# A change to a kernel

A Trainium2 kernel in raw Bass. Each change is traced through the code before it is run; then its result is given, and at the end why.

## The inputs

The reference program's inputs, by name, type and shape:

~~~text
x: float32 [16, 512, 256]
ctx_1024: float32 [16, 64, 256]
mask_SxS2_bk1: bool [512, 64]
L0_xattn_Wq: float32 [256, 256]
L0_xattn_Wk: float32 [256, 256]
L0_xattn_Wv: float32 [256, 256]
L0_xattn_wq_h: float32 [256, 16]
L0_xattn_bq_h: float32 [16]
L0_xattn_wk_h: float32 [256, 16]
L0_xattn_bk_h: float32 [16]
L0_xattn_wv_h: float32 [256, 16]
L0_xattn_bv_h: float32 [16]
L0_xattn_Wo: float32 [256, 256]
L0_ffn_w1: float32 [1024, 256]
L0_ffn_b1: float32 [1024]
L0_ffn_w2: float32 [256, 1024]
L0_ffn_b2: float32 [256]
~~~

## The kernel

This version passes the check below. Parts that the changes do not touch are left out, as marked.

~~~python
from contextlib import ExitStack
import concourse.bass as bass
from concourse import mybir
ALU = mybir.AluOpType
ACT = mybir.ActivationFunctionType
AX = mybir.AxisListType
F32 = mybir.dt.float32
F16 = mybir.dt.float16
BF16 = mybir.dt.bfloat16
U32 = mybir.dt.uint32
U8 = mybir.dt.uint8
P = 128
EPS = 1e-5
MASKED = -1000000000.0
X_SCALE = 2048.0
H_TOP = 2.0 ** 14
E_SCALE = 2.0 ** 15
MV_TOP = 2.0 ** 10
LEAST_BOUND = 1e-20
def xattn_ffn_kernel(nc, x, ctx_in, mask, Wq, Wk, Wv, wq_h, bq_h, wk_h, bk_h, wv_h, bv_h, Wo,
                     w1, b1, w2, b2, out):
    B, S, D = x.shape
    SK = ctx_in.shape[1]
    HD = wq_h.shape[1]
    H = w1.shape[0]
    T = S // P
    KD = D // P
    C = H // P
    Q = C // 2
    KT = B * SK // P
    HALF = 512
    NH = B * SK // HALF
    PAIRS = B // 2
    SCORE_SCALE = float(HD) ** -0.5
    V_AT = 32
# ... lines 36 to 38 left out
    with ExitStack() as stack:
        def sb(name, shape, dt=F32):
            return stack.enter_context(nc.sbuf_tensor(name, shape, dt))
        def sem(name):
            return stack.enter_context(nc.semaphore(name))
# ... lines 44 to 105 left out
        magnitudes = sb("magnitudes", [P, C * D], BF16)
        x_in = [sb(f"x_in{n}", [P, T, D]) for n in range(2)]
        x_res = [ctx_sb[:, n * T:(n + 1) * T, :] for n in range(2)]
        st_raw = [[sb(f"st_raw{n}{m}", [P, T, 6]) for m in range(2)] for n in range(2)]
# ... lines 110 to 124 left out
        eT = sb("eT", [P, 2, T, P], F16)
        x1 = [sb(f"x1{n}", [P, T, D]) for n in range(2)]
        x1b = [sb(f"x1b{n}", [P, T, D]) for n in range(2)]
        x_hi = [sb(f"x_hi{n}", [P, KD, S], F16) for n in range(2)]
# ... lines 129 to 132 left out
        psY = [stack.enter_context(nc.psum_tensor(f"psY{n}", [P, 2, 512], F32)) for n in range(2)]
        psZ = [stack.enter_context(nc.psum_tensor(f"psZ{n}", [P, 512], F32)) for n in range(2)]
        psW = [stack.enter_context(nc.psum_tensor(f"psW{n}", [P, 512], F32)) for n in range(2)]
        Y = [psY[n // 2][:, n % 2, :] for n in range(4)]
        Z = [ps[:, :] for ps in psZ]
        W = [ps[:, :] for ps in psW]
# ... lines 139 to 179 left out
        c_copied = sem("c_copied")
        V_copied = sem("V_copied")
        magnitudes1 = sem("magnitudes1")
        magnitudes2 = sem("magnitudes2")
# ... lines 184 to 233 left out
        def val(i, par, per, n):
            return i * (2 * per) + (per * par + n)
        def dma_val(i, par):
            return i * 16 + 16 * (par // 2 + 1)
        def wait(eng, s, v):
            if not isinstance(v, int) or v > 0:
                eng.wait_ge(s, v)
        def wait_apart(eng, s, v):
            if not isinstance(v, int) or v > 0:
                eng.wait_ge(s, v)
                eng.sem_inc(wait_carrier, 1)
        def has(i, par):
            return not isinstance(i, int) or 0 <= 2 * i + par < B
        def pipeline(eng, pair):
            pair(0)
            pair(1)
            with eng.Fori(2, PAIRS - 2) as i:
                pair(i)
            pair(PAIRS - 2)
            pair(PAIRS - 1)
            pair(PAIRS)
# ... lines 255 to 257 left out
        def _(sp):
            def rows(w):
                return w.rearrange("(k p) n -> p k n", p=P)
            def load_x(i, par):
                wait(sp, normed[0], val(i, par - 2, 1, 1))
                sp.dma_start(x_in[par % 2][:, :, :], x_v[i * 2 + par, :, :, :]) \
                  .then_inc(x_loaded[par % 2], 16)
            def load_res(i, par):
                wait(sp, x1_ready, val(i, par - 2, 1, 1))
                sp.dma_start(x_res[par % 2], x_v[i * 2 + par, :, :, :]) \
                  .then_inc(res_loaded[par % 2], 16)
            def store(i, par):
                wait(sp, out_ready, val(i, par, 1, 1))
                sp.dma_start(out_v[i * 2 + par, :, :, :], z_sb[par % 2][:, :, :]) \
                  .then_inc(out_stored[par % 2], 16)
            sp.dma_start(wk_sb[:, :, :], rows(Wk)).then_inc(loaded["wk"], 16)
            sp.dma_start(wq_sb[:, :, :], rows(Wq)).then_inc(loaded["wq"], 16)
            sp.dma_start(ctx_sb[:, :, :], ctx_in.rearrange("b t d -> (b t) d")
                         .rearrange("(n p) d -> p n d", p=P)).then_inc(loaded["ctx"], 16)
            sp.dma_start(wv_sb[:, :, :], rows(Wv)).then_inc(loaded["wv"], 16)
            load_x(0, 0)
            load_x(0, 1)
            sp.dma_start(wo_sb[:, :, :], rows(Wo)).then_inc(loaded["wo"], 16)
            sp.dma_start(b1_row[:, :], b1.rearrange("(c p) -> c p", p=P)).then_inc(loaded["b1"], 16)
            sp.dma_start(w1_sb[:, :, :], rows(w1)).then_inc(loaded["w1"], 16)
            sp.dma_start(mask_sb[:, :, :], mask.rearrange("(p j) t -> p j t", p=P)) \
              .then_inc(loaded["mask"], 16)
            sp.wait_ge(pe_ctxT, 4)
            load_res(0, 0)
            load_res(0, 1)
            sp.dma_start(w2_sb[:, :, :], rows(w2)).then_inc(loaded["w2"], 16)
            sp.dma_start(b2_bc[:, :], b2.rearrange("(a n) -> a n", a=1).to_broadcast([P, D])) \
              .then_inc(loaded["b2"], 16)
            load_x(0, 2)
            load_x(0, 3)
            def pair(i):
                for par in (2, 3):
                    if has(i, par):
                        load_res(i, par)
                for par in (4, 5):
                    if has(i, par):
                        load_x(i, par)
                if has(i, 0):
                    if has(i, -1):
                        store(i, -1)
                    store(i, 0)
                else:
                    for n in range(2):
                        sp.wait_ge((out_ready, out_half_ready)[n], (B, 1)[n])
                        sp.dma_start(out_v[B - 1, :, 2 * n:2 * n + 2, :],
                                     z_sb[(B - 1) % 2][:, 2 * n:2 * n + 2, :]) \
                          .then_inc(out_stored[(B - 1) % 2], 16)
            pipeline(sp, pair)
            for n, s in enumerate(out_stored):
                sp.wait_ge(s, 16 * (B // 2 + n))
        @block.gpsimd
        def _(pool):
# ... lines 315 to 329 left out
            pool.wait_ge(gaps_zeroed, 3)
            def norm(i, par, n, src):
                wait_apart(pool, stats[n], val(i, par, 1, 1))
                nc.gpsimd.tensor_scalar(vare[n][:, :], st[n][par % 2][:, :, 1], 1.0, EPS, ALU.mult, ALU.add) \
                    .then_inc(norm_steps[n], 1)
                nc.gpsimd.tensor_scalar(nmean[n][:, :], st[n][par % 2][:, :, 0], -1.0, 1.0, ALU.mult,
                                        ALU.mult).then_inc(norm_steps[n], 1)
                wait(pool, norm_steps[n], val(i, par, 4, 2))
                nc.gpsimd.tensor_tensor(rstd[n][:, :], vare[n][:, :], mhalf[:, :], ALU.pow) \
                    .then_inc(norm_steps[n], 1)
                wait(pool, norm_steps[n], val(i, par, 4, 3))
                nc.gpsimd.tensor_tensor(nmr[n][:, :], nmean[n][:, :], rstd[n][:, :], ALU.mult) \
                    .then_inc(norm_steps[n], 1)
                wait(pool, (x_turned, x1_turned)[n], val(i, par - 2, KD, KD))
                wait_apart(pool, norm_steps[n], val(i, par, 4, 4))
                for j in range(T):
                    last = nc.gpsimd.tensor_scalar(xh[n][par % 2][:, j, :], src[:, j, :],
                                                   rstd[n][:, j:j + 1], nmr[n][:, j:j + 1],
                                                   ALU.mult, ALU.add)
                last.then_inc(normed[n], 1)
# ... lines 350 to 355 left out
            def scale_sums(i, par):
                m = par % 2
                wait_apart(pool, e_summed, val(i, par, 1, 1))
                nc.gpsimd.tensor_scalar(esum_scaled[m][:, :], esum[m][:, :], mv_scale[:, 1:2], E_SCALE,
                                        ALU.mult, ALU.mult).then_inc(esum_used, 1)
            def add_b2(i, par):
                n = par % 2
                wait(pool, x1_ready, val(i, par, 1, 1))
                wait_apart(pool, out_ready, val(i, par - 2, 1, 1))
                for j in range(T):
                    last = nc.gpsimd.tensor_tensor(x1b[n][:, j, :], x1[n][:, j, :], b2_bc[:, :],
                                                   ALU.add)
                last.then_inc(x1b_ready, 1)
            def add_residual(i, par, tiles=range(T), scaled=2):
                n = par % 2
                wait(pool, x1b_ready, val(i, par, 1, 1))
                wait_apart(pool, z_scaled, val(i, par, 2, scaled))
                for j in tiles:
                    last = nc.gpsimd.tensor_tensor(z_sb[n][:, j, :], z_sb[n][:, j, :],
                                                   x1b[n][:, j, :], ALU.add)
                last.then_inc(out_ready, 1)
            norm(0, 0, 0, x_in[0])
            norm(0, 1, 0, x_in[1])
            shift(0, 0)
            shift(0, 1)
            scale_sums(0, 0)
            scale_sums(0, 1)
            norm(0, 0, 1, x1[0])
            norm(0, 2, 0, x_in[0])
            norm(0, 3, 0, x_in[1])
            norm(0, 1, 1, x1[1])
            pool.wait_ge(loaded["b2"], 16)
            add_b2(0, 0)
            def pair(i):
                if has(i, 2):
                    shift(i, 2)
                if has(i, 0):
                    if has(i, -1):
                        add_residual(i, -1)
                    if has(i, 2):
                        shift(i, 3)
                    add_b2(i, 1)
                    if has(i, 2):
                        scale_sums(i, 2)
                        scale_sums(i, 3)
                    if has(i, 4):
                        norm(i, 4, 0, x_in[0])
                        norm(i, 5, 0, x_in[1])
                    if has(i, 2):
                        norm(i, 2, 1, x1[0])
                    add_residual(i, 0)
                    if has(i, 2):
                        norm(i, 3, 1, x1[1])
                        add_b2(i, 2)
                else:
                    add_residual(i, -1, tiles=range(2), scaled=1)
            pipeline(pool, pair)
        @block.scalar
        def _(act):
            act.dma_start(kh_sb[:, :, :], wk_h.rearrange("(k p) h -> p k h", p=P)).then_inc(loaded["kq_heads"], 16)
            act.dma_start(qh_sb[:, :, :], wq_h.rearrange("(k p) h -> p k h", p=P)).then_inc(loaded["kq_heads"], 16)
            act.dma_start(vh_sb[:, :, :], wv_h.rearrange("(k p) h -> p k h", p=P)).then_inc(loaded["v_head"], 16)
            for dst, src in ((bk_col[:, :], bk_h), (bv_col[V_AT:, :], bv_h), (bq_col[:, :], bq_h)):
                act.dma_start(dst, src.rearrange("(p a) -> p a", a=1)).then_inc(loaded["biases"], 16)
            def copy_xT(i, par, banks):
                m = par % 2
                wait(act, scored, val(i, par - 2, 1, 1))
                for n, k in enumerate(reversed(range(KD))):
                    wait(act, x_turned, val(i, par, KD, n + 1))
                    nc.scalar.activation(xT_hi[m][:, k, :], banks[k], ACT.Copy,
                                         scale=X_SCALE).then_inc(xT_hi_copied, 1)
            def copy_x1T(i, par):
                m = par % 2
                for n, k in enumerate(reversed(range(KD))):
                    wait(act, x1_turned, val(i, par, KD, n + 1))
                    nc.scalar.activation(x_hi[m][:, k, :], W[k], ACT.Copy,
                                         scale=X_SCALE).then_inc(hi_copied, 1)
            def exp(i, par):
                m = par % 2
                wait(act, e_summed, val(i, par - 2, 1, 1))
                wait(act, e_split, val(i, par - 2, 1, 1))
                wait(act, sc_shifted, val(i, par, 1, 1))
                nc.scalar.activation(e_sb[m][:, :, :], sc[m][:, :, :], ACT.Exp).then_inc(exped, 1)
            def round_e(i, par):
                m = par % 2
                wait(act, e_turned, val(i, par - 2, 1, 1))
                wait(act, exped, val(i, par, 1, 1))
                nc.scalar.activation(e_hl[m][:, :, 0, :], e_sb[m][:, :, :], ACT.Copy,
                                     scale=E_SCALE).then_inc(e_hi_done, 1)
            def copy_eT(i):
                wait(act, attended, val(i, -1, 2, 2))
                wait(act, e_turned, val(i, 1, 1, 1))
                nc.scalar.activation(eT[:, :, :, :].rearrange("p b j t -> p (b j t)"),
                                     psW[0][:, :].bitcast(F16), ACT.Copy).then_inc(eT_copied, 1)
            def gelu(i, par, c):
                wait(act, y_ready, val(i, par, C, c + 1))
                y = psY[c // 2 % 2][:, c % 2, :]
                nc.scalar.activation(y, y, ACT.Gelu, bias=b1_col[:, c:c + 1],
                                     scale=alpha1x[:, c:c + 1]).then_inc(gelu_done, 1)
            def round_h(i, par, q):
                wait(act, z_added, val(i, par - 1, Q, q + 1))
                wait(act, gelu_done, val(i, par, C, 2 * q + 2))
                nc.scalar.activation(h_hi[q][:, :, :], psY[q % 2][:, :, :], ACT.Copy,
                                     scale=h_scale[:, :]).then_inc(h_hi_done, 1)
            def hidden(i, par, q):
                gelu(i, par, 2 * q)
                gelu(i, par, 2 * q + 1)
                round_h(i, par, q)
            def copy_V(n):
                act.wait_ge(pe_V, n + 1)
                nc.scalar.activation(V_hl[:, 2 * n:2 * n + 2, 0, :],
                                     V_bank[n].rearrange("p (b d) -> p b d", b=2),
                                     ACT.Copy, scale=mv_scale[:, 1:2]).then_inc(V_hi_copied, 1)
# ... lines 469 to 482 left out
            def copy_c(n):
                act.wait_ge(pe_c, n + 1)
                nc.scalar.activation(c_sb[:, n * HALF:(n + 1) * HALF], Y[n], ACT.Copy).then_inc(c_copied, 1)
# ... lines 486 to 522 left out
            round_e(0, 0)
            exp(0, 1)
            round_e(0, 1)
            copy_M(1)
            copy_c(1)
            copy_eT(0)
            signs_1()
            signs_2()
            row_sums_2()
            copy_x1T(0, 0)
            act.wait_ge(alpha1_ready, 1)
            act.wait_ge(b1_copied, 1)
            act.wait_ge(scales_ready, 1)
            def pair(i):
                first = isinstance(i, int) and i == 0
                second = isinstance(i, int) and i == 1
                if not has(i, 0):
                    return
                late = has(i, 2)
                hidden(i, 0, 0)
                if first:
                    copy_V(1)
                if late:
                    copy_xT(i, 2, W)
                if first:
                    copy_V(2)
                    copy_V(3)
                hidden(i, 0, 1)
                if late:
                    copy_xT(i, 3, W)
                hidden(i, 0, 2)
                copy_x1T(i, 1)
                if late:
                    exp(i, 2)
                    round_e(i, 2)
                    exp(i, 3)
                    round_e(i, 3)
                if first or second:
                    copy_V(4 + 2 * i)
                    copy_V(5 + 2 * i)
                hidden(i, 0, 3)
                if late:
                    copy_eT(i + 1)
                hidden(i, 1, 0)
                hidden(i, 1, 1)
                hidden(i, 1, 2)
                hidden(i, 1, 3)
                if late:
                    copy_x1T(i, 2)
            pipeline(act, pair)
        @block.vector
        def _(dve):
            def statistics(i, par, n, src):
                m = par % 2
                wait(dve, stats[n], val(i, par - 2, 1, 1))
                for j in range(T):
                    last = nc.vector.bn_stats(st_raw[n][m][:, j, :], src[:, j, :])
                last.then_inc(raw_stats[n], 1)
                wait(dve, normed[n], val(i, par - 2, 1, 1))
                wait_apart(dve, raw_stats[n], val(i, par, 1, 1))
                for j in range(T):
                    last = nc.vector.bn_aggr(st[n][m][:, j, :], st_raw[n][m][:, j, :])
                last.then_inc(stats[n], 1)
            def x_statistics(i, par):
                wait(dve, x_loaded[par % 2], dma_val(i, par))
                statistics(i, par, 0, x_in[par % 2])
            def split_xT(i, par, banks):
                m = par % 2
                for n, k in enumerate(reversed(range(KD))):
                    wait(dve, xT_hi_copied, val(i, par, KD, n + 1))
                    nc.vector.scalar_tensor_tensor(out=xT_lo[m][:, k, :], in0=banks[k], scalar=X_SCALE,
                                                   in1=xT_hi[m][:, k, :], op0=ALU.mult,
                                                   op1=ALU.subtract).then_inc(xT_copied, 1)
            def split_x1T(i, par):
                m = par % 2
                for n, k in enumerate(reversed(range(KD))):
                    wait(dve, hi_copied, val(i, par, KD, n + 1))
                    nc.vector.scalar_tensor_tensor(out=x_lo[m][:, k, :], in0=W[k], scalar=X_SCALE,
                                                   in1=x_hi[m][:, k, :], op0=ALU.mult,
                                                   op1=ALU.subtract).then_inc(lo_copied, 1)
            def scores(i, par, bank):
                m = par % 2
                wait(dve, scored, val(i, par, 1, 1))
                wait(dve, exped, val(i, par - 2, 1, 1))
                b0 = i * (2 * SK) + par * SK
                ps = bank.rearrange("p (j n t) -> p j n t", j=T, n=2)
                nc.vector.scalar_tensor_tensor(
                    out=sc[m][:, :, :], in0=ps[:, :, 0, :], scalar=score_unscale[:, :],
                    in1=c_sb[:, bass.ds(b0, SK)].unsqueeze(1).to_broadcast([P, T, SK]),
                    op0=ALU.mult, op1=ALU.add).then_inc(sc_steps, 1)
                wait(dve, sc_steps, val(i, par, 3, 1))
                nc.vector.scalar_tensor_tensor(
                    out=sc[m][:, :, :], in0=ps[:, :, 1, :], scalar=score_unscale[:, :],
                    in1=sc[m][:, :, :], op0=ALU.mult, op1=ALU.add).then_inc(sc_steps, 1)
                wait_apart(dve, sc_steps, val(i, par, 3, 2))
                nc.vector.copy_predicated(sc[m][:, :, :], mask_sb[:, :, :], masked_sb[:, :, :]) \
                    .then_inc(sc_steps, 1)
                wait(dve, sc_steps, val(i, par, 3, 3))
                nc.vector.tensor_reduce(nmax[m][:, :], sc[m][:, :, :], AX.X, ALU.max, negate=True) \
                    .then_inc(sc_maxed, 1)
            def split_e(i, par):
                m = par % 2
                wait(dve, e_hi_done, val(i, par, 1, 1))
                nc.vector.scalar_tensor_tensor(out=e_hl[m][:, :, 1, :], in0=e_sb[m][:, :, :],
                                               scalar=E_SCALE, in1=e_hl[m][:, :, 0, :],
                                               op0=ALU.mult, op1=ALU.subtract).then_inc(e_split, 1)
            def sum_e(i, par):
                m = par % 2
                wait(dve, exped, val(i, par, 1, 1))
                wait(dve, esum_used, val(i, par - 2, 1, 1))
                nc.vector.tensor_reduce(esum[m][:, :], e_sb[m][:, :, :], AX.X, ALU.add) \
                    .then_inc(e_summed, 1)
            def residual_and_statistics(i, par, banks):
                m = par % 2
                wait(dve, esum_used, val(i, par, 1, 1))
                nc.vector.reciprocal(einv[m][:, :], esum_scaled[m][:, :]).then_inc(einv_ready, 1)
                wait(dve, res_loaded[m], dma_val(i, par))
                wait(dve, x1b_ready, val(i, par - 2, 1, 1))
                wait(dve, einv_ready, val(i, par, 1, 1))
                for j in range(T):
                    if j % 2 == 0:
                        wait(dve, attended, val(i, par, 2, j // 2 + 1))
                    last = nc.vector.scalar_tensor_tensor(
                        out=x1[m][:, j, :], in0=banks[j // 2][:, (j % 2) * D:(j % 2 + 1) * D],
                        scalar=einv[m][:, j:j + 1], in1=x_res[m][:, j, :], op0=ALU.mult, op1=ALU.add)
                last.then_inc(x1_ready, 1)
                wait(dve, x1_ready, val(i, par, 1, 1))
                statistics(i, par, 1, x1[m])
            def lo(i, par, q):
                wait(dve, h_hi_done, val(i, par, Q, q + 1))
                nc.vector.scalar_tensor_tensor(out=h_lo[q][:, :, :], in0=psY[q % 2][:, :, :],
                                               scalar=h_scale[:, :], in1=h_hi[q][:, :, :],
                                               op0=ALU.mult, op1=ALU.subtract).then_inc(h_lo_done, 1)
            def scale_z(i, par):
                m = par % 2
                wait(dve, z_added, val(i, par, Q, Q))
                wait(dve, out_stored[m], dma_val(i, par - 2))
                for n in range(2):
                    nc.vector.tensor_tensor(
                        z_sb[m][:, 2 * n:2 * n + 2, :], Z[n].rearrange("p (j d) -> p j d", j=2),
                        alpha2_bc[:, :].unsqueeze(1).to_broadcast([P, 2, D]), ALU.mult) \
                        .then_inc(z_scaled, 1)
            def copy_V(n):
                dve.wait_ge(V_hi_copied, n + 1)
                nc.vector.scalar_tensor_tensor(
                    out=V_hl[:, 2 * n:2 * n + 2, 1, :],
                    in0=V_bank[n].rearrange("p (b d) -> p b d", b=2),
                    scalar=mv_scale[:, 1:2], in1=V_hl[:, 2 * n:2 * n + 2, 0, :],
                    op0=ALU.mult, op1=ALU.subtract).then_inc(V_copied, 1)
            def split_M(n):
                for k in range(KD):
                    m = n * KD + k
                    dve.wait_ge(M_hi_copied, m + 1)
                    part = M_hl[:, k, n * (B // 2):(n + 1) * (B // 2), :, :]
                    nc.vector.scalar_tensor_tensor(
                        out=part[:, :, 1, :], in0=M_bank[m].rearrange("p (b t) -> p b t", t=SK),
                        scalar=mv_scale[:, 0:1], in1=part[:, :, 0, :], op0=ALU.mult,
                        op1=ALU.subtract).then_inc(M_copied, 1)
            def bounds_of_hidden():
                dve.wait_ge(b1_copied, 1)
                nc.vector.scalar_tensor_tensor(out=b1_abs[:, :], in0=b1_col[:, :], scalar=-1.0,
                                               in1=b1_col[:, :], op0=ALU.mult, op1=ALU.max) \
                    .then_inc(scale_steps, 1)
                dve.wait_ge(magnitudes1, 1)
                nc.vector.tensor_scalar(alpha1x[:, :], abs1[:, :], 1.0 / (D * X_SCALE), None,
                                        ALU.mult).then_inc(alpha1_ready, 1)
                dve.wait_ge(scale_steps, 1)
                nc.vector.scalar_tensor_tensor(out=bound[:, :], in0=abs1[:, :], scalar=1.001,
                                               in1=b1_abs[:, :], op0=ALU.mult, op1=ALU.add) \
                    .then_inc(scale_steps, 1)
                dve.wait_ge(scale_steps, 2)
                nc.vector.tensor_reduce(top[:, :], bound[:, :], AX.X, ALU.max).then_inc(top_ready, 1)
            def largest_of_tops():
                dve.wait_ge(pe_top, 1)
                nc.vector.tensor_reduce(top_one[:, :], Y[1][0:1, 0:P], AX.X, ALU.max) \
                    .then_inc(top_one_ready, 1)
            def hidden_scales():
                dve.wait_ge(top_spread, 1)
                nc.vector.tensor_scalar(top[:, :], Y[1][:, P:P + 1], LEAST_BOUND, None, ALU.max) \
                    .then_inc(top_taken, 1)
                dve.wait_ge(top_taken, 1)
                nc.vector.tensor_scalar(pow2[:, :].bitcast(U32), top[:, :].bitcast(U32), 0x7F800000,
                                        None, ALU.bitwise_and).then_inc(scale_steps, 1)
                dve.wait_ge(scale_steps, 3)
                nc.vector.reciprocal(inv_pow2[:, :], pow2[:, :]).then_inc(scale_steps, 1)
                nc.vector.tensor_scalar(h_unscale[:, :], pow2[:, :], 1.0 / H_TOP, None,
                                        ALU.mult).then_inc(scale_steps, 1)
                dve.wait_ge(scale_steps, 5)
                nc.vector.tensor_scalar(h_scale[:, :], inv_pow2[:, :], H_TOP, None,
                                        ALU.mult).then_inc(scales_ready, 1)
# ... lines 713 to 769 left out
            nc.vector.tensor_copy(wkvh[:, :, V_AT:], Y[1][:, 0:KD * HD]
                                  .rearrange("p (k h) -> p k h", k=KD)).then_inc(v_head_copied, 1)
            x_statistics(0, 0)
            dve.wait_ge(loaded["biases"], 48)
            dve.wait_ge(consts, 5)
            nc.vector.tensor_scalar(bq_rep[:, :], ones[0:HD, :], bq_col[:, :], None,
                                    ALU.mult).then_inc(bq_ready, 1)
            for rows, b in ((slice(0, HD), bk_col[:, :]), (slice(V_AT, V_AT + HD), bv_col[V_AT:, :])):
                nc.vector.scalar_tensor_tensor(out=bias_abs[rows, :], in0=b, scalar=-1.0, in1=b,
                                               op0=ALU.mult, op1=ALU.max).then_inc(bias_abs_ready, 1)
            largest_kv(0)
            copy_keys(0)
            largest_kv(1)
            copy_keys(1)
            dve.wait_ge(kv_maxed, NH)
            nc.vector.tensor_tensor(kv_max[:, NH:], kv_max[:, 0:1], kv_max[:, 1:2], ALU.max) \
                .then_inc(kv_maxed, 1)
            dve.wait_ge(kv_maxed, NH + 1)
            dve.wait_ge(bias_abs_ready, 2)
            for col, scale in ((0, SCORE_SCALE), (1, 1.0)):
                rows = slice(col * V_AT, col * V_AT + HD)
                nc.vector.tensor_scalar(mags[rows, col:col + 1], kv_max[rows, NH:], bias_abs[rows, :],
                                        scale, ALU.add, ALU.mult).then_inc(mags_ready, 1)
            dve.wait_ge(pe_wo_b1, 1)
            nc.vector.tensor_copy(wo_sum[V_AT:, :], Y[2][V_AT:V_AT + HD, 0:D]).then_inc(wo_copied, 1)
            nc.vector.tensor_copy(b1_col[:, :], Y[2][:, D:D + C]).then_inc(b1_copied, 1)
            dve.wait_ge(kq_heads_copied, 2)
            dve.wait_ge(wo_copied, 1)
            for col, src, at in ((2, wqhT[:, :], 0), (3, wo_sum[V_AT:, :], V_AT)):
                nc.vector.tensor_reduce(mags[at:at + HD, col:col + 1], src, AX.X, ALU.max,
                                        apply_absolute_value=True).then_inc(mags_ready, 1)
            dve.wait_ge(pe_mags, 1)
            nc.vector.tensor_reduce(mags_top[:, :], Z[1][0:4, 0:P], AX.X, ALU.max) \
                .then_inc(mags_top_ready, 1)
            dve.wait_ge(mags_top_ready, 1)
            nc.vector.tensor_scalar(mags_diag[:, :], ident[0:4, 0:4], mags_top[:, :], None,
                                    ALU.mult).then_inc(mags_diag_ready, 1)
            scales_of_M_and_V()
            split_xT(0, 0, W)
            split_M(0)
            x_statistics(0, 1)
            dve.wait_ge(c_copied, 1)
            dve.wait_ge(loaded["mask"], 16)
            scores(0, 0, W[0])
            split_xT(0, 1, Z)
            scores(0, 1, W[1])
            bounds_of_hidden()
            sum_e(0, 0)
            split_e(0, 0)
            sum_e(0, 1)
            split_e(0, 1)
            copy_V(0)
            largest_of_tops()
            residual_and_statistics(0, 0, W)
            hidden_scales()
            split_M(1)
            residual_and_statistics(0, 1, Z)
            x_statistics(0, 2)
            split_x1T(0, 0)
            x_statistics(0, 3)
            diagonals()
            scale_alpha2()
            def pair(i):
                first = isinstance(i, int) and i == 0
                second = isinstance(i, int) and i == 1
                prev = has(i, -1)
                late = has(i, 2)
                if prev:
                    lo(i, -1, 3)
                if not has(i, 0):
                    scale_z(i, -1)
                    dve.wait_ge(z_scaled, 2 * B)
                    dve.wait_ge(x1b_ready, B)
                    m = (B - 1) % 2
                    nc.vector.tensor_tensor(z_sb[m][:, 2:4, :], z_sb[m][:, 2:4, :], x1b[m][:, 2:4, :],
                                            ALU.add).then_inc(out_half_ready, 1)
                    return
                if first:
                    copy_V(1)
                if late:
                    split_xT(i, 2, W)
                if first:
                    copy_V(2)
                    copy_V(3)
                if prev:
                    scale_z(i, -1)
                lo(i, 0, 0)
                if late:
                    scores(i, 2, W[0])
                lo(i, 0, 1)
                if late:
                    split_xT(i, 3, W)
                    scores(i, 3, W[0])
                lo(i, 0, 2)
                split_x1T(i, 1)
                if first or second:
                    copy_V(4 + 2 * i)
                    copy_V(5 + 2 * i)
                if has(i, 4):
                    x_statistics(i, 4)
                if late:
                    split_e(i, 2)
                    split_e(i, 3)
                lo(i, 0, 3)
                if late:
                    sum_e(i, 2)
                    sum_e(i, 3)
                if has(i, 4):
                    x_statistics(i, 5)
                if late:
                    residual_and_statistics(i, 2, W)
                lo(i, 1, 0)
                scale_z(i, 0)
                lo(i, 1, 1)
                if late:
                    residual_and_statistics(i, 3, W)
                lo(i, 1, 2)
                if late:
                    split_x1T(i, 2)
            pipeline(dve, pair)
        @block.tensor
        def _(pe):
            def turn_square(n, w, name):
                pe.wait_ge(loaded[name], 16)
                for k in range(KD):
                    for m in range(KD):
                        last = nc.tensor.transpose(Y[n][:, k * D + m * P:k * D + (m + 1) * P],
                                                   w[:, m, k * P:(k + 1) * P], ident[:, :])
                last.then_inc(pe_wT, 1)
            def turn_context():
                pe.wait_ge(loaded["ctx"], 16)
                for k in range(KD):
                    for h in range(NH):
                        ps = (Z[0], Z[1], W[0], W[1])[k * NH + h]
                        for t in range(HALF // P):
                            last = nc.tensor.transpose(ps[:, t * P:(t + 1) * P],
                                                       ctx_sb[:, h * (HALF // P) + t, k * P:(k + 1) * P],
                                                       ident[:, :])
                        last.then_inc(pe_ctxT, 1)
            def key_and_query_heads():
                pe.wait_ge(loaded["kq_heads"], 32)
                pe.wait_ge(wT_copied, 1)
                for m in range(KD):
                    at = D + m * HD
                    for k in range(KD):
                        nc.tensor.matmul(Y[3][:, at:at + HD], wkT[:, k, m * P:(m + 1) * P],
                                         kh_sb[:, k, :], start=(k == 0), stop=(k == KD - 1))
                pe.wait_ge(wT_copied, 2)
                for k in range(KD):
                    last = nc.tensor.matmul(Y[3][0:HD, 0:D], qh_sb[:, k, :], wqT[:, k, :],
                                            start=(k == 0), stop=(k == KD - 1))
                last.then_inc(pe_kq_heads, 1)
            def value_head():
                pe.wait_ge(loaded["v_head"], 16)
                pe.wait_ge(wvT_copied, 1)
                for m in range(KD):
                    for k in range(KD):
                        last = nc.tensor.matmul(Y[1][:, m * HD:(m + 1) * HD], wvT[:, k, m * P:(m + 1) * P],
                                                vh_sb[:, k, :], start=(k == 0), stop=(k == KD - 1))
                last.then_inc(pe_v_head, 1)
# ... lines 930 to 976 left out
            def values(n):
                for m in range(2):
                    last = nc.tensor.matmul(V_bank[n][:, m * D:(m + 1) * D],
                                            vhT[V_AT:, 2 * n + m, :, :].rearrange("p h t -> p (h t)"),
                                            wo_sum[V_AT:, :], start=True, stop=True)
                last.then_inc(pe_V, 1)
            def turn_w1():
                pe.wait_ge(loaded["w1"], 16)
                for n in range(4):
                    if n == 0:
                        pe.wait_ge(V_copied, 1)
                    elif n == 1:
                        pe.wait_ge(top_taken, 1)
# ... lines 990 to 1011 left out
            def turn(n, par, k, bank):
                for j in range(T):
                    last = nc.tensor.transpose(bank[:, j * P:(j + 1) * P],
                                               xh[n][par % 2][:, j, k * P:(k + 1) * P], ident[:, :])
                last.then_inc((x_turned, x1_turned)[n], 1)
            def score(i, par, bank):
                m = par % 2
                wait(pe, xT_copied, val(i, par, KD, KD))
                for j in range(T):
                    for n, (k, part) in enumerate((k, part) for k in range(KD)
                                                  for part in (xT_hi[m], xT_lo[m])):
                        last = nc.tensor.matmul(bank[:, j * 2 * SK:(j + 1) * 2 * SK],
                                                part[:, k, j * P:(j + 1) * P],
                                                M_hl[:, k, i * 2 + par, :, :].rearrange("p n t -> p (n t)"),
                                                start=(n == 0), stop=(n == 2 * KD - 1))
                last.then_inc(scored, 1)
            def turn_e(par):
                ps = psW[0][:, :].bitcast(F16)
                for j in range(T):
                    at = (par % 2) * T * P + j * P
                    last = nc.tensor.transpose(ps[:, at:at + P],
                                               e_hl[par % 2][:, j, :, :].rearrange("p n t -> p (n t)"),
                                               ident16[:, :])
                last.then_inc(e_turned, 1)
            def attend(i, par, banks):
                for j in range(T):
                    for n in range(2):
                        last = nc.tensor.matmul(banks[j // 2][:, (j % 2) * D:(j % 2 + 1) * D],
                                                eT[:, par % 2, j, :], V_hl[:, i * 2 + par, n, :],
                                                start=(n == 0), stop=(n == 1))
                    if j % 2:
                        last.then_inc(attended, 1)
            def first_product(i, par, c):
                q = c // 2
                if c == 0:
                    wait(pe, lo_copied, val(i, par, KD, KD))
                if c % 2 == 0:
                    wait(pe, h_lo_done, val(i, par, Q, q - 1))
                n = 0
                for k in range(KD):
                    for part in (x_hi, x_lo):
                        last = nc.tensor.matmul(psY[q % 2][:, c % 2, :], sgn1T[:, k, c * P:(c + 1) * P],
                                                part[par % 2][:, k, :], start=(n == 0), stop=(n == 2 * KD - 1))
                        n += 1
                last.then_inc(y_ready, 1)
            def second_product(i, par, q):
                if q == 0:
                    wait(pe, z_scaled, val(i, par - 1, 2, 2))
                wait(pe, h_lo_done, val(i, par, Q, q + 1))
                for u in range(2):
                    for j in range(T):
                        for n, part in enumerate((h_hi, h_lo)):
                            last = nc.tensor.matmul(psZ[j // 2][:, (j % 2) * D:(j % 2 + 1) * D],
                                                    part[q][:, u, j * P:(j + 1) * P],
                                                    sgn2T[:, 2 * q + u, :],
                                                    start=(q == 0 and u == 0 and n == 0 and j % 2 == 0),
                                                    stop=(q == Q - 1 and u == 1 and n == 1 and j % 2 == 1))
                last.then_inc(z_added, 1)
# ... lines 1070 to 1083 left out
            score_weights(0, 0)
            spread_mags()
            score_weights(0, 1)
            score_constants(0)
            pe.wait_ge(mags_all_copied, 1)
            pe.wait_ge(normed[0], 2)
            for k in reversed(range(KD)):
                turn(0, 1, k, Z[k])
            pe.wait_ge(M_copied, 2)
            score(0, 0, W[0])
            pe.wait_ge(c_copied, 1)
            values(0)
            score(0, 1, W[1])
            score_weights(1, 0)
            score_weights(1, 1)
            score_constants(1)
            pe.wait_ge(e_split, 1)
            turn_e(0)
            turn_top()
            pe.wait_ge(e_split, 2)
            turn_e(1)
            pe.wait_ge(eT_copied, 1)
            pe.wait_ge(V_copied, 1)
            attend(0, 0, W)
            attend(0, 1, Z)
            spread_top()
            turn_w1()
            turn_w2()
            pe.wait_ge(normed[1], 1)
            for k in reversed(range(KD)):
                turn(1, 0, k, W[k])
            for n in range(4):
                pe.wait_ge(sgn1T_ready, n + 1)
                pe.wait_ge(sgn2T_ready, n + 1)
            def pair(i):
                first = isinstance(i, int) and i == 0
                second = isinstance(i, int) and i == 1
                prev = has(i, -1)
                late = has(i, 2)
                if prev:
                    second_product(i, -1, 2)
                if not has(i, 0):
                    second_product(i, -1, 3)
                    return
                first_product(i, 0, 0)
                first_product(i, 0, 1)
                if first:
                    pe.wait_ge(x1_ready, 2)
                    values(1)
                    sum_alpha2()
                if late:
                    wait(pe, lo_copied, val(i, 0, KD, KD))
                    wait(pe, normed[0], val(i, 2, 1, 1))
                    for k in reversed(range(KD)):
                        turn(0, 2, k, W[k])
                if prev:
                    second_product(i, -1, 3)
                if first:
                    pe.wait_ge(alpha2_ready, 1)
                    values(2)
                    pe.wait_ge(V_copied, 2)
                    values(3)
                first_product(i, 0, 2)
                if late:
                    score(i, 2, W[0])
                first_product(i, 0, 3)
                if late:
                    wait(pe, normed[0], val(i, 3, 1, 1))
                    turn(0, 3, 1, W[1])
                    wait(pe, sc_steps, val(i, 2, 3, 2))
                    turn(0, 3, 0, W[0])
                if first:
                    pe.wait_ge(V_copied, 4)
                second_product(i, 0, 0)
                first_product(i, 0, 4)
                if late:
                    score(i, 3, W[0])
                first_product(i, 0, 5)
                wait(pe, normed[1], val(i, 1, 1, 1))
                if late:
                    turn(1, 1, 1, W[1])
                    wait(pe, sc_steps, val(i, 3, 3, 2))
                    turn(1, 1, 0, W[0])
                else:
                    wait(pe, lo_copied, val(i, 0, KD, KD))
                    turn(1, 1, 1, W[1])
                    turn(1, 1, 0, W[0])
                second_product(i, 0, 1)
                if first or second:
                    wait(pe, lo_copied, val(i, 1, KD, KD))
                    values(4 + 2 * i)
                    values(5 + 2 * i)
                first_product(i, 0, 6)
                first_product(i, 0, 7)
                second_product(i, 0, 2)
                first_product(i, 1, 0)
                first_product(i, 1, 1)
                if late:
                    if first or second:
                        pe.wait_ge(V_copied, 6 + 2 * i)
                    wait(pe, lo_copied, val(i, 1, KD, KD))
                    wait(pe, e_split, val(i, 3, 1, 1))
                    turn_e(2)
                    turn_e(3)
                    wait(pe, eT_copied, i + 2)
                    attend(i, 2, W)
                second_product(i, 0, 3)
                first_product(i, 1, 2)
                first_product(i, 1, 3)
                second_product(i, 1, 0)
                if late:
                    wait(pe, x1_ready, val(i, 2, 1, 1))
                    attend(i, 3, W)
                first_product(i, 1, 4)
                first_product(i, 1, 5)
                second_product(i, 1, 1)
                first_product(i, 1, 6)
                first_product(i, 1, 7)
                if late:
                    wait(pe, x1_ready, val(i, 3, 1, 1))
                    wait(pe, normed[1], val(i, 2, 1, 1))
                    for k in reversed(range(KD)):
                        turn(1, 2, k, W[k])
            pipeline(pe, pair)
_INS = ['x', 'ctx_1024', 'mask_SxS2_bk1', 'L0_xattn_Wq', 'L0_xattn_Wk', 'L0_xattn_Wv', 'L0_xattn_wq_h',
        'L0_xattn_bq_h', 'L0_xattn_wk_h', 'L0_xattn_bk_h', 'L0_xattn_wv_h', 'L0_xattn_bv_h',
        'L0_xattn_Wo', 'L0_ffn_w1', 'L0_ffn_b1', 'L0_ffn_w2', 'L0_ffn_b2']
def kernel(**inputs):
    import numpy as _np
    import concourse.bacc as _bacc
    from concourse import mybir as _mybir
    from concourse.bass_utils import run_bass_kernel_spmd as _run
    nc = _bacc.Bacc("TRN2", target_bir_lowering=False, num_devices=1)
    arrays, args = {}, []
    for name in _INS:
        a = _np.ascontiguousarray(inputs[name])
        arrays[f"in_{name}"] = a
        args.append(nc.dram_tensor(f"in_{name}", a.shape, _mybir.dt.from_np(a.dtype), kind="ExternalInput").ap())
    out = nc.dram_tensor("out_x", arrays["in_x"].shape, _mybir.dt.float32, kind="ExternalOutput").ap()
    xattn_ffn_kernel(nc, *args, out)
    r = _run(nc, [arrays], core_ids=[0])
    return r.results[0]["out_x"]
~~~

## The check

Each version is built for the chip and then run in the instruction-level simulator with its race detector on. The run must end, and the outputs must be finite and agree with the reference within bounds. A version can fail by a data race, a semaphore race, a deadlock, NaN or inf, wrong values, a read of memory that it has not written, or a refusal by the build. The simulator fills memory that was never written with NaN and refuses most reads of bytes that still belong to an earlier tile.

## Change 1, to the kernel above

~~~diff
--- before.py
+++ after.py
@@ -560,15 +560,17 @@
                 if first or second:
                     copy_V(4 + 2 * i)
                     copy_V(5 + 2 * i)
-                hidden(i, 0, 3)
+                gelu(i, 0, 6)
+                gelu(i, 0, 7)
                 if late:
                     copy_eT(i + 1)
+                round_h(i, 0, 3)
                 hidden(i, 1, 0)
                 hidden(i, 1, 1)
                 hidden(i, 1, 2)
+                if late:
+                    copy_x1T(i, 2)
                 hidden(i, 1, 3)
-                if late:
-                    copy_x1T(i, 2)
             pipeline(act, pair)
         @block.vector
         def _(dve):
@@ -614,6 +616,8 @@
                 nc.vector.scalar_tensor_tensor(
                     out=sc[m][:, :, :], in0=ps[:, :, 1, :], scalar=score_unscale[:, :],
                     in1=sc[m][:, :, :], op0=ALU.mult, op1=ALU.add).then_inc(sc_steps, 1)
+            def mask_and_max(i, par):
+                m = par % 2
                 wait_apart(dve, sc_steps, val(i, par, 3, 2))
                 nc.vector.copy_predicated(sc[m][:, :, :], mask_sb[:, :, :], masked_sb[:, :, :]) \
                     .then_inc(sc_steps, 1)
@@ -632,7 +636,7 @@
                 wait(dve, esum_used, val(i, par - 2, 1, 1))
                 nc.vector.tensor_reduce(esum[m][:, :], e_sb[m][:, :, :], AX.X, ALU.add) \
                     .then_inc(e_summed, 1)
-            def residual_and_statistics(i, par, banks):
+            def residual(i, par, banks):
                 m = par % 2
                 wait(dve, esum_used, val(i, par, 1, 1))
                 nc.vector.reciprocal(einv[m][:, :], esum_scaled[m][:, :]).then_inc(einv_ready, 1)
@@ -646,8 +650,9 @@
                         out=x1[m][:, j, :], in0=banks[j // 2][:, (j % 2) * D:(j % 2 + 1) * D],
                         scalar=einv[m][:, j:j + 1], in1=x_res[m][:, j, :], op0=ALU.mult, op1=ALU.add)
                 last.then_inc(x1_ready, 1)
+            def x1_statistics(i, par):
                 wait(dve, x1_ready, val(i, par, 1, 1))
-                statistics(i, par, 1, x1[m])
+                statistics(i, par, 1, x1[par % 2])
             def lo(i, par, q):
                 wait(dve, h_hi_done, val(i, par, Q, q + 1))
                 nc.vector.scalar_tensor_tensor(out=h_lo[q][:, :, :], in0=psY[q % 2][:, :, :],
@@ -811,8 +816,10 @@
             dve.wait_ge(c_copied, 1)
             dve.wait_ge(loaded["mask"], 16)
             scores(0, 0, W[0])
+            mask_and_max(0, 0)
             split_xT(0, 1, Z)
             scores(0, 1, W[1])
+            mask_and_max(0, 1)
             bounds_of_hidden()
             sum_e(0, 0)
             split_e(0, 0)
@@ -820,10 +827,12 @@
             split_e(0, 1)
             copy_V(0)
             largest_of_tops()
-            residual_and_statistics(0, 0, W)
+            residual(0, 0, W)
+            x1_statistics(0, 0)
             hidden_scales()
             split_M(1)
-            residual_and_statistics(0, 1, Z)
+            residual(0, 1, Z)
+            x1_statistics(0, 1)
             x_statistics(0, 2)
             split_x1T(0, 0)
             x_statistics(0, 3)
@@ -851,41 +860,47 @@
                 if first:
                     copy_V(2)
                     copy_V(3)
+                if late:
+                    scores(i, 2, W[0])
+                lo(i, 0, 0)
+                if late:
+                    mask_and_max(i, 2)
+                    split_xT(i, 3, W)
+                lo(i, 0, 1)
                 if prev:
                     scale_z(i, -1)
-                lo(i, 0, 0)
-                if late:
-                    scores(i, 2, W[0])
-                lo(i, 0, 1)
-                if late:
-                    split_xT(i, 3, W)
+                if late:
                     scores(i, 3, W[0])
+                    mask_and_max(i, 3)
                 lo(i, 0, 2)
                 split_x1T(i, 1)
                 if first or second:
                     copy_V(4 + 2 * i)
                     copy_V(5 + 2 * i)
+                if late:
+                    split_e(i, 2)
+                    split_e(i, 3)
                 if has(i, 4):
                     x_statistics(i, 4)
-                if late:
-                    split_e(i, 2)
-                    split_e(i, 3)
                 lo(i, 0, 3)
                 if late:
                     sum_e(i, 2)
                     sum_e(i, 3)
+                    residual(i, 2, W)
+                lo(i, 1, 0)
+                if late:
+                    x1_statistics(i, 2)
+                lo(i, 1, 1)
+                if late:
+                    residual(i, 3, W)
+                scale_z(i, 0)
+                if late:
+                    x1_statistics(i, 3)
+                lo(i, 1, 2)
+                if late:
+                    split_x1T(i, 2)
                 if has(i, 4):
                     x_statistics(i, 5)
-                if late:
-                    residual_and_statistics(i, 2, W)
-                lo(i, 1, 0)
-                scale_z(i, 0)
-                lo(i, 1, 1)
-                if late:
-                    residual_and_statistics(i, 3, W)
-                lo(i, 1, 2)
-                if late:
-                    split_x1T(i, 2)
             pipeline(dve, pair)
         @block.tensor
         def _(pe):
@@ -1121,8 +1136,9 @@
                 prev = has(i, -1)
                 late = has(i, 2)
                 if prev:
+                    second_product(i, -1, 1)
+                if not has(i, 0):
                     second_product(i, -1, 2)
-                if not has(i, 0):
                     second_product(i, -1, 3)
                     return
                 first_product(i, 0, 0)
@@ -1137,7 +1153,7 @@
                     for k in reversed(range(KD)):
                         turn(0, 2, k, W[k])
                 if prev:
-                    second_product(i, -1, 3)
+                    second_product(i, -1, 2)
                 if first:
                     pe.wait_ge(alpha2_ready, 1)
                     values(2)
@@ -1152,9 +1168,8 @@
                     turn(0, 3, 1, W[1])
                     wait(pe, sc_steps, val(i, 2, 3, 2))
                     turn(0, 3, 0, W[0])
-                if first:
-                    pe.wait_ge(V_copied, 4)
-                second_product(i, 0, 0)
+                if prev:
+                    second_product(i, -1, 3)
                 first_product(i, 0, 4)
                 if late:
                     score(i, 3, W[0])
@@ -1168,16 +1183,17 @@
                     wait(pe, lo_copied, val(i, 0, KD, KD))
                     turn(1, 1, 1, W[1])
                     turn(1, 1, 0, W[0])
-                second_product(i, 0, 1)
+                if first:
+                    pe.wait_ge(V_copied, 4)
+                second_product(i, 0, 0)
                 if first or second:
                     wait(pe, lo_copied, val(i, 1, KD, KD))
                     values(4 + 2 * i)
                     values(5 + 2 * i)
                 first_product(i, 0, 6)
                 first_product(i, 0, 7)
-                second_product(i, 0, 2)
+                second_product(i, 0, 1)
                 first_product(i, 1, 0)
-                first_product(i, 1, 1)
                 if late:
                     if first or second:
                         pe.wait_ge(V_copied, 6 + 2 * i)
@@ -1185,25 +1201,27 @@
                     wait(pe, e_split, val(i, 3, 1, 1))
                     turn_e(2)
                     turn_e(3)
+                first_product(i, 1, 1)
+                second_product(i, 0, 2)
+                if late:
                     wait(pe, eT_copied, i + 2)
                     attend(i, 2, W)
-                second_product(i, 0, 3)
                 first_product(i, 1, 2)
                 first_product(i, 1, 3)
-                second_product(i, 1, 0)
+                second_product(i, 0, 3)
+                first_product(i, 1, 4)
                 if late:
                     wait(pe, x1_ready, val(i, 2, 1, 1))
                     attend(i, 3, W)
-                first_product(i, 1, 4)
                 first_product(i, 1, 5)
-                second_product(i, 1, 1)
-                first_product(i, 1, 6)
-                first_product(i, 1, 7)
+                second_product(i, 1, 0)
                 if late:
                     wait(pe, x1_ready, val(i, 3, 1, 1))
                     wait(pe, normed[1], val(i, 2, 1, 1))
                     for k in reversed(range(KD)):
                         turn(1, 2, k, W[k])
+                first_product(i, 1, 6)
+                first_product(i, 1, 7)
             pipeline(pe, pair)
 _INS = ['x', 'ctx_1024', 'mask_SxS2_bk1', 'L0_xattn_Wq', 'L0_xattn_Wk', 'L0_xattn_Wv', 'L0_xattn_wq_h',
         'L0_xattn_bq_h', 'L0_xattn_wk_h', 'L0_xattn_bk_h', 'L0_xattn_wv_h', 'L0_xattn_bv_h',
~~~

### Trace

1. The diff in order.
 - ACT `pair`: `hidden(i, 0, 3)` is split and `copy_eT(i + 1)` goes before `round_h(i, 0, 3)`; `copy_x1T(i, 2)` goes before `hidden(i, 1, 3)`. Touches psY, W, `h_hi`, `x_hi`, `eT`.
 - DVE helpers: `scores` is split into `scores` and `mask_and_max`; `residual_and_statistics` becomes `residual` and `x1_statistics`.
 - DVE prelude: the split helpers are called in the old order.
 - DVE `pair`: `scores(i, 2)` goes before `lo(i, 0, 0)`, `scale_z(i, -1)` after `lo(i, 0, 1)`, `split_e` before `x_statistics(i, 4)`, `scale_z(i, 0)` after `residual(i, 3, W)`, and `x_statistics(i, 5)` to the very end.
 - PE `pair`: each second product is issued two first products later; the `V_copied` 4 wait moves with `second_product(i, 0, 0)`; `turn_e`, `attend(i, 3, W)` and `turn(1, 2, ...)` shift among the first products.
 - Pool and SP have no hunk.

2. Constants. `turn` fills a 512-column bank with T transposes of P, so T = 4. `h_hi[q]` covers two c blocks. The `gelu` and first-product calls go up to c = 7, so C = 8, Q = 4. `Y[n][:, k * D ...]` and `turn` with k = 1, 0 give KD = 2. `val(i, par, per, n)` is `2*per*i + per*par + n`.

3. Does the later `second_product` starve `round_h`? `round_h` waits `z_added` at `val(i, par - 1, Q, q + 1)`. For par 0: q=0 needs product (-1, 0), issued in the previous pair; q=1 needs (-1, 1), first in this pair; q=2 needs (-1, 2), before `first_product(i, 0, 2)`; q=3 needs (-1, 3), before `first_product(i, 0, 4)`. First products wait for `h_lo_done` q-1: (0, 4) needs `lo(0)`, (0, 6) needs `lo(1)`, (1, 0) needs `lo(2)`, (1, 2) needs `lo(3)`. Each chain ends in a product issued earlier. For par 1, `first_product(i, 1, 4)` needs round (1, 0), which needs product (0, 0), already issued; (1, 6) needs (0, 1), also issued. Closed.

4. Does the Z accumulator get overwritten? `second_product(i, 0, 0)` waits `z_scaled` `val(i, -1, 2, 2)`. `scale_z(i, -1)` waits all four products of -1, and product (-1, 3) is issued before `first_product(i, 0, 4)`. DVE reaches `scale_z` after `lo(i, 0, 1)`, which does not need the new accumulation. For i = 0 there is no previous block, and `pe.wait_ge(V_copied, 4)` still stands before the first product on Z. `V_bank` is left out and is not guessed at. The printed chain closes.

5. Does `scores(i, 2, W[0])` before `lo(i, 0, 0)` block? It waits for `scored`, from `score(i, 2, W[0])`, behind `first_product(i, 0, 2)`. That product waits `h_lo_done` `val(i, 0, 4, 0)`, which `lo(i, -1, 3)` meets at the top of the DVE pair. PE's later `sc_steps` wait is `val(i, 2, 3, 2)`, met by the two increments inside `scores`. The third increment, from `mask_and_max(i, 2)`, comes before `scores(i, 3)`, so the count of 3 per block holds. `split_xT(i, 3)` needs ACT past `hidden(i, 0, 1)`, whose inputs step 3 supplies. Closed.

6. ACT's `copy_eT(i + 1)` waits `e_turned`; `turn_e(3)` is now behind `first_product(i, 1, 0)`, which waits for `lo(i, 0, 2)` and `split_x1T(i, 1)`. `e_split` for block 3 comes before DVE `lo(i, 0, 3)`, so `round_h(i, 0, 3)` behind the copy is not needed for it. `attend(i, 2, W)` still waits `eT_copied`. Closed.

7. Can `x_statistics(i, 5)` sit at the end of DVE's pair? Its consumer is Pool. The unchanged Pool lines read `norm(i, 4, 0, x_in[0])`, `norm(i, 5, 0, x_in[1])`, then `norm(i, 2, 1, x1[0])`. The second begins with `wait_apart(pool, stats[n], val(i, par, 1, 1))`: at i = 0, `stats[0] >= 6`.
 DVE supplies `stats[0]` 1 to 4 in the prelude (blocks 0 to 3), 5 by `x_statistics(0, 4)`, and 6 only by `x_statistics(0, 5)`. Its preceding call is `split_x1T(0, 2)`.

8. What does `split_x1T(0, 2)` need? It waits `hi_copied` at `val(0, 2, 2, 1)` = 5. Blocks 0 and 1 give 4. The fifth comes from ACT `copy_x1T(0, 2)`, which waits `x1_turned >= 5`. PE makes that increment in `turn(1, 2, 1, W[1])`, behind `wait(pe, normed[1], val(i, 2, 1, 1))`, i.e. `normed[1] >= 3`.
 Pool raises `normed[1]` to 1 and 2 in the prelude by `norm(0, 0, 1, ...)` and `norm(0, 1, 1, ...)`. The third is the last instruction of `norm(0, 2, 1, x1[0])`, which stands behind `norm(0, 5, 0, ...)` in the same stream, whose wait is for 6.

9. Could another increment break this cycle? `stats[0]` is incremented only by `statistics` with n = 0, and `normed[1]` only by `norm` with n = 1. The left-out Pool lines near `norm` hold `shift`, which is called by name and is not a norm. The cycle is Pool `norm(0, 5, 0)` -> DVE `x_statistics(0, 5)` -> DVE `split_x1T(0, 2)` -> ACT `copy_x1T(0, 2)` -> PE `turn(1, 2, ...)` -> Pool `norm(0, 2, 1)` -> Pool `norm(0, 5, 0)`. In the old order `x_statistics(i, 5)` came before both residuals, so no such edge existed. At i = 0 `has(0, 4)` and `has(0, 2)` are true, since the loop form implies B well above 4.

10. Is something else met before it? `residual(0, 2, W)` waits `esum_used` 3, which Pool's `scale_sums(0, 2)` supplies ahead of the norms, and `x1b_ready` 1 from the prelude. `residual(0, 3, W)` waits `x1b_ready` 2, from `add_b2(0, 1)`, also ahead. `attend(i, 3, W)` keeps its `x1_ready` wait, so W is read out first. `x1_statistics(0, 3)` waits `normed[1]` 2, present. `scale_z(0, 0)` needs four products of block 0, all reachable. No unordered access shows in these moves, and the engines arrive at the cycle.

11. Ranking: the five-link wait cycle in the first pair holds on every schedule, because each link is either stream order or a semaphore with a single source. The reordered PSUM uses stay guarded. The forecast is that the run stops in pair 0, with Pool short of `stats[0]` = 6, DVE short of `hi_copied` = 5 and PE short of `normed[1]` = 3.

Verdict before the run: it deadlocks (chance of passing: 2 in 100).

### Result

The version deadlocked.

~~~text
DeadlockException: Deadlock detected!
simulate(): machine quiescent with 46 timeline(s) still parked — deadlock:
  core 0 I-1704: parked on SemWait { wait: SyncWait { sync_type: semaphore, id: 200, ant_name: Some("hi_copied"), wait_mode: sem_ge_imm, wait_value: Some(5), wait_reg: None }, receive_overhead_ns: 7 }
  core 0 I-2752: parked on SemWait { wait: SyncWait { sync_type: semaphore, id: 181, ant_name: Some("normed1"), wait_mode: sem_ge_imm, wait_value: Some(3), wait_reg: None }, receive_overhead_ns: 29 }
~~~

## Trying a fix

Steps 7 to 9 found it: DVE's `split_x1T(0, 2)` parks at `hi_copied` 5, PE at `normed1` 3. The repair is to issue `x_statistics(i, 5)` before `split_x1T(i, 2)`; directly after `lo(i, 1, 2)` is the latest such place and keeps the other moves.

~~~diff
--- before.py
+++ after.py
@@ -898,8 +898,8 @@
                     x1_statistics(i, 3)
                 lo(i, 1, 2)
-                if late:
-                    split_x1T(i, 2)
                 if has(i, 4):
                     x_statistics(i, 5)
+                if late:
+                    split_x1T(i, 2)
             pipeline(dve, pair)
         @block.tensor
~~~

`lo(i, 1, 2)` needs first products up to (1, 5), which PE issues before `turn(1, 2, ...)`, so DVE reaches `x_statistics(i, 5)` without `normed[1]`. Its load needs only block 3's norm. Pool then passes `norm(i, 5, 0)` and serves PE. Counts and memory are unchanged. The printed waits also close in later pairs and the drain; the remaining risk is a race that the deadlock hid, perhaps over left-out `V_bank`. Chance of passing: 88 in 100.

The patched version passed the check.

The run confirms that placing `x_statistics(i, 5)` before `split_x1T(i, 2)` cures the deadlock, and no race over `V_bank` appeared; the patched version was not run on a chip. The patch gives up only that one placement at the pair's end. "Its load needs only block 3's norm" is false: SP issues `load_x(i, 5)` behind both `load_res` calls, which wait for `x1_ready`. "Without `normed[1]`" is too broad: `x1_statistics(i, 3)` stands ahead of `x_statistics(i, 5)` and waits for `normed[1]` at block 1's count, 2 in the first pair. What DVE no longer needs there is the third increment, from `norm(0, 2, 1, x1[0])`. The printed lines show no second place to mend.

## Why change 1 failed

The rule comes from the code: each engine issues its stream in order, so a call's waits also hold back every later call of that stream. Before the change, `x_statistics(i, 5)` came before `split_x1T(i, 2)`, so Pool could safely issue `norm(i, 5, 0, x_in[1])` ahead of `norm(i, 2, 1, x1[0])`. A chip would hang too: the Trainium skill, in "Debugging Trainium Hangs", lists unsatisfiable semaphore waits as a cause.

The trace in hindsight. The trace's forecast was right, and steps 7 and 8 decided it. One count in step 11 is false: "five-link wait cycle". The chain in step 9 has six arrows, four of them semaphore waits (`stats[0]`, `hi_copied`, `x1_turned`, `normed[1]`) and two of them stream order, on DVE and Pool. Step 9 takes the left-out Pool lines near `norm` to hold `shift`, which is unseen; the message fits that. The patched version keeps the reordered second products, `scores`, `copy_eT` and attends, so the closures of steps 3 to 6 and 10 survive this check.

To carry over. When a producer call moves later in one engine's stream, list what it now stands behind, and check that none of it depends, directly or through other engines, on work that its consumer's stream issues after waiting for it.
